# Block phase: the second feed-forward's output goes through the token buffer, with the store and hand-over synchronisation reworked

A Trainium2 kernel in raw Bass, reviewed for correctness before it was run.

## The reference

~~~python
import numpy as np
import jax
import jax.numpy as jnp
def _softmax(x, axis=-1):
    return jax.nn.softmax(x, axis=axis)
def _gelu(x):
    return jax.nn.gelu(x, approximate=True)
def _silu(x):
    return jax.nn.silu(x)
def _sigmoid(x):
    return jax.nn.sigmoid(x)
def _layernorm(x, axis=-1, eps=1e-05):
    m = jnp.mean(x, axis=axis, keepdims=True)
    v = jnp.var(x, axis=axis, keepdims=True)
    return (x - m) / jnp.sqrt(v + eps)
def _scatter_add(tgt, idx, src, axis=0):
    return tgt.at[idx].add(src)
def _segment_sum(src, seg, n):
    return jax.ops.segment_sum(src, seg, n)
kernel_name = 'mk_hybrid_d1_jaxref_r4_552907'
def setup_inputs(seed: int=0):
    np.random.seed(seed)
    _w = jnp.asarray
    def _L0_attn_a_setup():
        import jax, jax.numpy as jnp
        import numpy as np
        B, L, D = (2, 512, 256)
        H = 16
        DH = D // H
        FACTOR = 0.6
        U = max(1, min(L, int(FACTOR * L)))
        def _split_heads(x):
            b, l, d = x.shape
            return x.reshape(b, l, H, DH).transpose(0, 2, 1, 3)
        key = jax.random.key(seed)
        ks = jax.random.split(key, 9)
        s = 0.02
        return {'x': jax.random.normal(ks[0], (B, L, D), dtype=jnp.float32), 'Wq': jax.random.normal(ks[1], (D, D), dtype=jnp.float32) * s, 'bq': jnp.zeros((D,), dtype=jnp.float32), 'Wk': jax.random.normal(ks[2], (D, D), dtype=jnp.float32) * s, 'bk': jnp.zeros((D,), dtype=jnp.float32), 'Wv': jax.random.normal(ks[3], (D, D), dtype=jnp.float32) * s, 'bv': jnp.zeros((D,), dtype=jnp.float32), 'Wo': jax.random.normal(ks[4], (D, D), dtype=jnp.float32) * s, 'bo': jnp.zeros((D,), dtype=jnp.float32)}
    _L0_attn_a_in = _L0_attn_a_setup()
    def _L0_attn_b_setup():
        import jax, jax.numpy as jnp
        import numpy as np
        D_MODEL = 256
        N_HEADS = 16
        D_K = D_MODEL // N_HEADS
        D_HID = 4 * D_MODEL
        GATE_TEMP = 16.0
        RMS_EPS = 1e-06
        LN_EPS = 1e-05
        def _rmsnorm(x, scale):
            norm = jnp.sqrt(jnp.sum(x * x, axis=-1, keepdims=True))
            rms = norm / np.sqrt(x.shape[-1]).astype(np.float32)
            return x / (rms + RMS_EPS) * scale
        def _silu(x):
            return x * jax.nn.sigmoid(x)
        def _gla(x, wq, wk, wv, wg1, bg1, wg2, bg2, wog, bog, wo):
            xb = jnp.swapaxes(x, 0, 1)
            B, T, C = xb.shape
            H, dk = (N_HEADS, D_K)
            q = (xb @ wq.T).reshape(B, T, H, dk)
            k = (xb @ wk.T).reshape(B, T, H, dk)
            v = (xb @ wv.T).reshape(B, T, H, dk)
            gate_hidden = _silu(xb @ wg1.T + bg1)
            alpha = jax.nn.sigmoid((gate_hidden @ wg2.T + bg2) / GATE_TEMP).reshape(B, T, H, dk)
            qT, kT, vT, aT = (jnp.moveaxis(a, 1, 0) for a in (q, k, v, alpha))
            S0 = jnp.zeros((B, H, dk, dk), xb.dtype)
            def step(S, qkva):
                q_t, k_t, v_t, a_t = qkva
                S = a_t[..., None] * S + k_t[..., :, None] * v_t[..., None, :]
                o_t = jnp.einsum('bhk,bhkv->bhv', q_t, S)
                return (S, o_t)
            S_final, oT = jax.lax.scan(step, S0, (qT, kT, vT, aT))
            o = jnp.moveaxis(oT, 0, 1)
            mu = jnp.mean(o, axis=-1, keepdims=True)
            var = jnp.mean((o - mu) ** 2, axis=-1, keepdims=True)
            o = (o - mu) / jnp.sqrt(var + LN_EPS)
            o = o.reshape(B, T, H * dk)
            out_gate = _silu(xb @ wog.T + bog)
            out = o * out_gate @ wo.T
            return (jnp.swapaxes(out, 0, 1), S_final)
        def _reference_tuple_inner(x, scale1, scale2, wq, wk, wv, wg1, bg1, wg2, bg2, wog, bog, wo, w_gate, w_up, w_down):
            attn_out, new_cache = _gla(_rmsnorm(x, scale1), wq, wk, wv, wg1, bg1, wg2, bg2, wog, bog, wo)
            x = x + attn_out
            normed = _rmsnorm(x, scale2)
            ffn = _silu(normed @ w_gate.T) * (normed @ w_up.T) @ w_down.T
            x = x + ffn
            return (x, new_cache)
        key = jax.random.key(seed)
        ks = jax.random.split(key, 20)
        s = 0.02
        def w(k, shape):
            return jax.random.normal(k, shape, dtype=jnp.float32) * s
        inp = {'x': jax.random.normal(ks[0], (512, 4, D_MODEL), dtype=jnp.float32), 'scale1': jnp.ones((D_MODEL,), jnp.float32), 'scale2': jnp.ones((D_MODEL,), jnp.float32), 'wq': w(ks[1], (D_MODEL, D_MODEL)), 'wk': w(ks[2], (D_MODEL, D_MODEL)), 'wv': w(ks[3], (D_MODEL, D_MODEL)), 'wg1': w(ks[4], (16, D_MODEL)), 'bg1': jnp.zeros((16,), jnp.float32), 'wg2': w(ks[5], (D_MODEL, 16)), 'bg2': jnp.zeros((D_MODEL,), jnp.float32), 'wog': w(ks[6], (D_MODEL, D_MODEL)), 'bog': jnp.zeros((D_MODEL,), jnp.float32), 'wo': w(ks[7], (D_MODEL, D_MODEL)), 'w_gate': w(ks[8], (D_HID, D_MODEL)), 'w_up': w(ks[9], (D_HID, D_MODEL)), 'w_down': w(ks[10], (D_MODEL, D_HID))}
        return inp
    _L0_attn_b_in = _L0_attn_b_setup()
    def _L0_ffn_setup():
        import jax, jax.numpy as jnp
        import numpy as np
        IN_F, OUT_F, BLOCK, NBLK = (256, 1024, 64, 16)
        TOPK = NBLK // 4
        key = jax.random.key(seed)
        ks = jax.random.split(key, 7)
        s = 1.0 / np.sqrt(IN_F)
        s2 = 1.0 / np.sqrt(OUT_F)
        return {'x': jax.random.normal(ks[0], (4, 1024, IN_F), jnp.float32), 'router_w': jax.random.uniform(ks[1], (NBLK, IN_F), jnp.float32, -s, s), 'router_b': jax.random.uniform(ks[2], (NBLK,), jnp.float32, -s, s), 'w1': jax.random.uniform(ks[3], (OUT_F, IN_F), jnp.float32, -s, s), 'b1': jax.random.uniform(ks[4], (OUT_F,), jnp.float32, -s, s), 'w2': jax.random.uniform(ks[5], (IN_F, OUT_F), jnp.float32, -s2, s2), 'b2': jax.random.uniform(ks[6], (IN_F,), jnp.float32, -s2, s2)}
    _L0_ffn_in = _L0_ffn_setup()
    _d = {'L0_attn_a_x': _L0_attn_a_in['x'], 'L0_attn_a_Wq': _L0_attn_a_in['Wq'], 'L0_attn_a_bq': _L0_attn_a_in['bq'], 'L0_attn_a_Wk': _L0_attn_a_in['Wk'], 'L0_attn_a_bk': _L0_attn_a_in['bk'], 'L0_attn_a_Wv': _L0_attn_a_in['Wv'], 'L0_attn_a_bv': _L0_attn_a_in['bv'], 'L0_attn_a_Wo': _L0_attn_a_in['Wo'], 'L0_attn_a_bo': _L0_attn_a_in['bo'], 'L0_attn_b_scale1': _L0_attn_b_in['scale1'], 'L0_attn_b_scale2': _L0_attn_b_in['scale2'], 'L0_attn_b_wq': _L0_attn_b_in['wq'], 'L0_attn_b_wk': _L0_attn_b_in['wk'], 'L0_attn_b_wv': _L0_attn_b_in['wv'], 'L0_attn_b_wg1': _L0_attn_b_in['wg1'], 'L0_attn_b_bg1': _L0_attn_b_in['bg1'], 'L0_attn_b_wg2': _L0_attn_b_in['wg2'], 'L0_attn_b_bg2': _L0_attn_b_in['bg2'], 'L0_attn_b_wog': _L0_attn_b_in['wog'], 'L0_attn_b_bog': _L0_attn_b_in['bog'], 'L0_attn_b_wo': _L0_attn_b_in['wo'], 'L0_attn_b_w_gate': _L0_attn_b_in['w_gate'], 'L0_attn_b_w_up': _L0_attn_b_in['w_up'], 'L0_attn_b_w_down': _L0_attn_b_in['w_down'], 'L0_ffn_router_w': _L0_ffn_in['router_w'], 'L0_ffn_router_b': _L0_ffn_in['router_b'], 'L0_ffn_w1': _L0_ffn_in['w1'], 'L0_ffn_b1': _L0_ffn_in['b1'], 'L0_ffn_w2': _L0_ffn_in['w2'], 'L0_ffn_b2': _L0_ffn_in['b2']}
    _x0 = _d['L0_attn_a_x']
    _d['L0_attn_a_x'] = jax.random.normal(jax.random.fold_in(jax.random.key(seed), 1), (8, 512, 256), dtype=_x0.dtype)
    del _x0
    return _d
def reference(L0_attn_a_x, L0_attn_a_Wq, L0_attn_a_bq, L0_attn_a_Wk, L0_attn_a_bk, L0_attn_a_Wv, L0_attn_a_bv, L0_attn_a_Wo, L0_attn_a_bo, L0_attn_b_scale1, L0_attn_b_scale2, L0_attn_b_wq, L0_attn_b_wk, L0_attn_b_wv, L0_attn_b_wg1, L0_attn_b_bg1, L0_attn_b_wg2, L0_attn_b_bg2, L0_attn_b_wog, L0_attn_b_bog, L0_attn_b_wo, L0_attn_b_w_gate, L0_attn_b_w_up, L0_attn_b_w_down, L0_ffn_router_w, L0_ffn_router_b, L0_ffn_w1, L0_ffn_b1, L0_ffn_w2, L0_ffn_b2):
    def _L0_attn_a_ref(x, Wq, bq, Wk, bk, Wv, bv, Wo, bo):
        import jax, jax.numpy as jnp
        import numpy as np
        B, L, D = (2, 512, 256)
        H = 16
        DH = D // H
        FACTOR = 0.6
        U = max(1, min(L, int(FACTOR * L)))
        def _split_heads(x):
            b, l, d = x.shape
            return x.reshape(b, l, H, DH).transpose(0, 2, 1, 3)
        b, l, _ = x.shape
        scale = 1.0 / jnp.sqrt(jnp.asarray(DH, dtype=x.dtype))
        q = _split_heads(x @ Wq + bq)
        k = _split_heads(x @ Wk + bk)
        v = _split_heads(x @ Wv + bv)
        scores = jnp.einsum('bhqd,bhkd->bhqk', q, k) * scale
        sparsity = scores.max(axis=-1) - scores.mean(axis=-1)
        _, top_idx = jax.lax.top_k(sparsity, U)
        q_sel = jnp.take_along_axis(q, top_idx[..., None], axis=2)
        scores_sel = jnp.einsum('bhud,bhkd->bhuk', q_sel, k) * scale
        attn = jax.nn.softmax(scores_sel, axis=-1)
        out_sel = jnp.einsum('bhuk,bhkd->bhud', attn, v)
        bi = jnp.arange(b)[:, None, None]
        hi = jnp.arange(H)[None, :, None]
        out = jnp.zeros_like(q).at[bi, hi, top_idx].set(out_sel)
        out = out.transpose(0, 2, 1, 3).reshape(b, l, D)
        return out @ Wo + bo
    def _L0_attn_b_ref(x, scale1, scale2, wq, wk, wv, wg1, bg1, wg2, bg2, wog, bog, wo, w_gate, w_up, w_down):
        import jax, jax.numpy as jnp
        import numpy as np
        D_MODEL = 256
        N_HEADS = 16
        D_K = D_MODEL // N_HEADS
        D_HID = 4 * D_MODEL
        GATE_TEMP = 16.0
        RMS_EPS = 1e-06
        LN_EPS = 1e-05
        def _rmsnorm(x, scale):
            norm = jnp.sqrt(jnp.sum(x * x, axis=-1, keepdims=True))
            rms = norm / np.sqrt(x.shape[-1]).astype(np.float32)
            return x / (rms + RMS_EPS) * scale
        def _silu(x):
            return x * jax.nn.sigmoid(x)
        def _gla(x, wq, wk, wv, wg1, bg1, wg2, bg2, wog, bog, wo):
            xb = jnp.swapaxes(x, 0, 1)
            B, T, C = xb.shape
            H, dk = (N_HEADS, D_K)
            q = (xb @ wq.T).reshape(B, T, H, dk)
            k = (xb @ wk.T).reshape(B, T, H, dk)
            v = (xb @ wv.T).reshape(B, T, H, dk)
            gate_hidden = _silu(xb @ wg1.T + bg1)
            alpha = jax.nn.sigmoid((gate_hidden @ wg2.T + bg2) / GATE_TEMP).reshape(B, T, H, dk)
            qT, kT, vT, aT = (jnp.moveaxis(a, 1, 0) for a in (q, k, v, alpha))
            S0 = jnp.zeros((B, H, dk, dk), xb.dtype)
            def step(S, qkva):
                q_t, k_t, v_t, a_t = qkva
                S = a_t[..., None] * S + k_t[..., :, None] * v_t[..., None, :]
                o_t = jnp.einsum('bhk,bhkv->bhv', q_t, S)
                return (S, o_t)
            S_final, oT = jax.lax.scan(step, S0, (qT, kT, vT, aT))
            o = jnp.moveaxis(oT, 0, 1)
            mu = jnp.mean(o, axis=-1, keepdims=True)
            var = jnp.mean((o - mu) ** 2, axis=-1, keepdims=True)
            o = (o - mu) / jnp.sqrt(var + LN_EPS)
            o = o.reshape(B, T, H * dk)
            out_gate = _silu(xb @ wog.T + bog)
            out = o * out_gate @ wo.T
            return (jnp.swapaxes(out, 0, 1), S_final)
        def _reference_tuple_inner(x, scale1, scale2, wq, wk, wv, wg1, bg1, wg2, bg2, wog, bog, wo, w_gate, w_up, w_down):
            attn_out, new_cache = _gla(_rmsnorm(x, scale1), wq, wk, wv, wg1, bg1, wg2, bg2, wog, bog, wo)
            x = x + attn_out
            normed = _rmsnorm(x, scale2)
            ffn = _silu(normed @ w_gate.T) * (normed @ w_up.T) @ w_down.T
            x = x + ffn
            return (x, new_cache)
        return _reference_tuple_inner(x, scale1, scale2, wq, wk, wv, wg1, bg1, wg2, bg2, wog, bog, wo, w_gate, w_up, w_down)[0]
    def _L0_ffn_ref(x, router_w, router_b, w1, b1, w2, b2):
        import jax, jax.numpy as jnp
        import numpy as np
        IN_F, OUT_F, BLOCK, NBLK = (256, 1024, 64, 16)
        TOPK = NBLK // 4
        x_shape = x.shape
        xf = x.reshape(-1, IN_F)
        n = xf.shape[0]
        prob = jax.nn.softmax(xf @ router_w.T + router_b, axis=-1)
        _, idx = jax.lax.top_k(prob, TOPK)
        mask = jnp.zeros((n, NBLK), bool).at[jnp.arange(n)[:, None], idx].set(True)
        w1b = w1.reshape(NBLK, BLOCK, IN_F)
        b1b = b1.reshape(NBLK, BLOCK)
        h = jnp.einsum('nd,ibd->nib', xf, w1b) + b1b
        h = jnp.where(mask[:, :, None], h, jnp.zeros((), h.dtype))
        h = jax.nn.relu(h)
        w2b = w2.reshape(IN_F, NBLK, BLOCK)
        y = jnp.einsum('nib,dib->nd', jnp.where(mask[:, :, None], h, 0.0), w2b) + b2
        return y.reshape(x_shape)
    x = L0_attn_a_x
    x = x + _L0_attn_a_ref(_layernorm(x, axis=-1), L0_attn_a_Wq, L0_attn_a_bq, L0_attn_a_Wk, L0_attn_a_bk, L0_attn_a_Wv, L0_attn_a_bv, L0_attn_a_Wo, L0_attn_a_bo)
    x = x + _L0_ffn_ref(_layernorm(x, axis=-1), L0_ffn_router_w, L0_ffn_router_b, L0_ffn_w1, L0_ffn_b1, L0_ffn_w2, L0_ffn_b2)
    x = x + _L0_attn_b_ref(_layernorm(x, axis=-1), L0_attn_b_scale1, L0_attn_b_scale2, L0_attn_b_wq, L0_attn_b_wk, L0_attn_b_wv, L0_attn_b_wg1, L0_attn_b_bg1, L0_attn_b_wg2, L0_attn_b_bg2, L0_attn_b_wog, L0_attn_b_bog, L0_attn_b_wo, L0_attn_b_w_gate, L0_attn_b_w_up, L0_attn_b_w_down)
    x = x + _L0_ffn_ref(_layernorm(x, axis=-1), L0_ffn_router_w, L0_ffn_router_b, L0_ffn_w1, L0_ffn_b1, L0_ffn_w2, L0_ffn_b2)
    return x
_drawn_inputs = setup_inputs
def setup_inputs(seed=0):
    import zlib
    import numpy as np
    out = dict(_drawn_inputs(seed))
    spreads = {'L0_attn_a_bq': (0.0, 0.356),
     'L0_attn_a_bk': (0.0, 2.0),
     'L0_attn_a_bv': (0.0, 0.1),
     'L0_attn_a_bo': (0.0, 0.1),
     'L0_attn_b_scale1': (1.0, 0.6),
     'L0_attn_b_scale2': (1.0, 0.6),
     'L0_attn_b_bg1': (0.0, 2.0),
     'L0_attn_b_bg2': (0.0, 2.0),
     'L0_attn_b_bog': (0.0, 0.772)}
    factors = {'L0_attn_a_Wk': 3.14,
     'L0_attn_a_Wv': 6.974,
     'L0_attn_b_wg1': 59.454,
     'L0_attn_b_wg2': 51.196,
     'L0_attn_b_w_gate': 2.972,
     'L0_attn_b_w_up': 2.969,
     'L0_attn_b_w_down': 2.964,
     'L0_ffn_b1': 4.953}
    for name, (base, spread) in spreads.items():
        noise = np.random.default_rng([zlib.crc32(name.encode()), seed]).standard_normal(out[name].shape)
        drawn = base * np.exp(spread * noise) if base else spread * noise
        out[name] = jnp.asarray(drawn.astype(out[name].dtype))
    for name, factor in factors.items():
        out[name] = (out[name] * factor).astype(out[name].dtype)
    return out
~~~

## The kernel before

This version passed the check below.

Parts that the change does not touch are left out, as marked.

~~~python
from contextlib import ExitStack
import concourse.bass as bass
from concourse import mybir
ALU = mybir.AluOpType
ACT = mybir.ActivationFunctionType
AX_X = mybir.AxisListType.X
F32 = mybir.dt.float32
F32R = mybir.dt.float32r
BF16 = mybir.dt.bfloat16
P = 128
B, L, D = 8, 512, 256
H, DH = 16, 16
NC = D // P
NT = L // P
HU = P // DH
NPAIR = HU // 2
NMS = NPAIR * NT
HG = 4
OR = DH + 1
KEEP = max(1, min(L, int(0.6 * L)))
DROP = L - KEEP
ROUNDS = -(-DROP // 8)
PADS = ROUNDS * 8 - DROP
BIG = 3.0e38
GONE = -3.2e38
LN_EPS = 1e-5
QS = 0.25
PASSES = ((0, 0), (0, 1), (1, 0))
VZ_STRIDE = 1160
PT_BUFS = 4
DVE_LINKS = 18
DVE_LINKS_B = 50
TASKS = [["V", "X0", "X1", "Q", "K", "O0", "mean", "mx", "O1"],
         ["V", "Q", "K", "O0", "mean", "mx", "O1"]]
TASKS_FIRST = ["X0", "X1", "Q0", "K0", "mean0", "Q1", "K1", "mean1", "V", "mx"]
AT = {"V": 1, "X0": 3, "X1": 4, "Q": 6, "K": 7, "O0": 8, "mean": 9, "mx": 13, "O1": 15}
SCORES_AT = [1, 1, 2, 1, 1, 2, 1, 1, 2, 1, 1, 2, 0, 0, 0, 0]
# ... lines 38 to 42 left out
def per_batch(kinds):
    return sum(t in kinds for g in (0, 1) for t in TASKS[g])
def constant_wait(eng, const):
    eng.wait_ge(const["ready"], const["count"])
class Link:
    def __init__(self, eng, sem, const):
        self.eng, self.sem, self.const, self.base, self.n = eng, sem, const, 0, 0
    def __call__(self, ins, alone=False):
# ... lines 51 to 62 left out
def attention(nc, ctx, dram, sb, ps, sem, const):
# ... lines 64 to 127 left out
    NPRO = len(TASKS_FIRST)
    NTASK = sum(map(len, TASKS))
# ... lines 130 to 132 left out
    def sp(eng):
        ld = lambda out, in_, s: eng.dma_start(out, in_).then_inc(s, 16)
        ld(x_in[:, :, :], dram["x"][0].rearrange("(t p) c -> p t c", p=P), x_loaded)
        for n, name in enumerate(("Wq", "Wk", "Wo")):
# ... lines 137 to 182 left out
    def pool(eng):
# ... lines 184 to 195 left out
        with eng.Fori(0, B - 1) as b:
            eng.wait_ge(xn_ready, b + 1)
            g.dma_start(x_in[:, :, :], dram["x_tiles"][:, bass.ts(b + 1, NT), :]).then_inc(x_next, 16)
            power(b + 1)
    def dve(eng):
# ... lines 201 to 224 left out
        link(v.tensor_scalar(bq[:, :], bq[:, :], QS, None, ALU.mult))
        v.tensor_scalar(bkL[:, :], bk[:, :], float(L), None, ALU.mult).then_inc(w_ready, 1)
        def layer_norm(i):
            if isinstance(i, int):
# ... lines 229 to 236 left out
            link(last)
            v.tensor_scalar(ve[:, :], mv[:, :, 1], LN_EPS, None, ALU.add).then_inc(var_ready, 1)
        def normalise(i):
            eng.wait_ge(rstd_ready, i + 1)
# ... lines 241 to 312 left out
        def step(b, g, last):
# ... lines 314 to 316 left out
            for m in range(NMS):
# ... lines 318 to 324 left out
                for t in todo:
# ... lines 326 to 330 left out
                    elif t[0] == "X":
                        split_x(int(t[1]), 2 * (b + 1) + int(t[1]))
                    elif t in "QK":
                        low("QK".index(t), u + 2, g)
                    elif t[0] == "O":
                        outputs(b, g, int(t[1]), no)
                    elif t == "mx":
                        maxima(u + 1, no, 1 - g)
# ... lines 339 to 348 left out
        eng.wait_ge(sp_in, 16)
        link(v.tensor_scalar(race[:, PADS:], spars[:, ::-1], -1.0, None, ALU.mult))
        for _ in range(ROUNDS):
            link(v.max(top8[:, :], race[:, :]))
            link(v.match_replace(race[:, :], top8[:, :], race[:, :], GONE))
        v.tensor_scalar(sel[:, :], race[:, PADS:][:, ::-1], GONE, None,
                        ALU.not_equal).then_inc(sel_ready, 1)
        eng.wait_ge(selT_done, 1)
        v.tensor_copy(selT[:, :, :], bank[0][:, :].rearrange("p (t r) -> p t r", t=NT)).then_inc(selT_ready, 1)
        return link
    def act(eng):
        a = nc.scalar
        a.dma_start(bq[:, :], dram["bq"]).then_inc(w_in, 16)
        a.dma_start(bk[:, :], dram["bk"]).then_inc(w_in, 16)
        def x_out(c, no):
            eng.wait_ge(task_done, no + 1)
            a.activation(xT[:, c, :], misc[:, :], ACT.Copy).then_inc(xT_ready, 1)
        def high(which, w, g, no):
            bias = (bq, bk)[which]
            eng.wait_ge(task_done, no + 1)
            if which == 0 and not (isinstance(w, int) and w == 0):
                for j in range(NPAIR):
                    eng.wait_ge(st_in[j], 16 * 12 * w)
# ... lines 372 to 385 left out
        eng.wait_ge(w_ready, 1)
        x_out(0, 0)
        x_out(1, 1)
        for w in range(2):
            high(0, w, w, TASKS_FIRST.index(f"Q{w}"))
            high(1, w, w, TASKS_FIRST.index(f"K{w}"))
            mean_out(w, TASKS_FIRST.index(f"mean{w}"))
        def step(b, g, last):
            u = 2 * b + g
            todo = tasks_of(last, g)
            for m in range(NMS):
                exps(u, m)
                for t in todo:
# ... lines 399 to 401 left out
                    if t[0] == "X":
                        x_out(int(t[1]), no)
                    elif t in "QK":
                        high("QK".index(t), u + 2, g, no)
                    elif t == "mean":
                        mean_out(g, no)
                    elif t[0] == "O":
                        o_out(u, int(t[1]))
        with eng.Fori(0, B - 1) as b:
            step(b, 0, False)
# ... lines 412 to 414 left out
    def pe(eng):
# ... lines 416 to 450 left out
        def scores(n, i, buf):
            j, qt = divmod(i, NT)
            if not (isinstance(n, int) and n == 0):
                eng.wait_ge(max_done, n)
            for e in range(2):
# ... lines 456 to 474 left out
        eng.wait_ge(init_done, 5)
        eng.wait_ge(const["ready"], const["count"])
        eng.wait_ge(w_ready, 1)
        eng.wait_ge(stage_free, 3)
# ... lines 479 to 503 left out
        def step(b, g, last):
# ... lines 505 to 507 left out
            for m in range(NMS):
# ... lines 509 to 515 left out
                if m < NMS - 1:
                    eng.wait_ge(exp_done, NMS * u + m + 1)
                    scores_T(m + 1, g)
                elif not (last and g == 1):
                    eng.wait_ge(exp_done, NMS * u + m + 1)
                    eng.wait_ge(m_in, 64 * (u + 2))
# ... lines 522 to 539 left out
        def task(b, last, g, t):
# ... lines 541 to 562 left out
            elif t[0] == "X":
                if t == "X0":
                    eng.wait_ge(xn_ready, b + 2)
                x_task(int(t[1]))
            elif t in "QK":
                eng.wait_ge(xT_split, 2 * (b + 2))
# ... lines 569 to 575 left out
            else:
                gr = int(t[1])
                eng.wait_ge(oT_ready, 2 * u + gr + 2)
                o_task(gr)
# ... lines 580 to 589 left out
    return locals()
def project(nc, dram, sb, ps, sem, const, A):
    xi = [A["x_in"], sb("x_in2", [P, NT, D], F32)]
    om = [A["xn"], sb("xn2", [P, NT, D], F32)]
    hi = [A["xT_hi"], sb("xT_hi2", [P, NC, L], F32R)]
    lo = [A["xT_lo"], sb("xT_lo2", [P, NC, L], F32R)]
    oa, selT, bo_all, w_o, ident = A["oa"], A["selT"], A["bo_all"], A["w_o"], const["ident"]
    x_in, x_biased = sem("p_x_in"), sem("p_x_biased")
    masked, tr_done, hi_ready, lo_ready = sem("p_masked"), sem("p_tr_done"), sem("p_hi"), sem("p_lo")
    prod_done, x1_ready, x1_out = sem("p_prod"), sem("p_x1_ready"), sem("p_x1_out")
    def sp(eng):
        with eng.Fori(0, B // 2) as i:
            eng.wait_ge(x1_out, 32 * (i + 1))
            for p in range(2):
                eng.dma_start(xi[p][:, :, :], dram["x_tiles"][:, bass.ts(2 * i + p, NT), :]).then_inc(x_in, 16)
            for p in range(2):
                eng.wait_ge(x1_ready, 2 * i + p + 1)
                eng.dma_start(dram["x1_tiles"][:, bass.ts(2 * i + p, NT), :], xi[p][:, :, :]).then_inc(x1_out, 16)
        eng.wait_ge(x1_out, 32 + 16 * B)
    def pool(eng):
        with eng.Fori(0, B // 2) as i:
            for p in range(2):
                eng.wait_ge(x_in, 32 * (i + 1))
                nc.gpsimd.tensor_tensor(xi[p][:, :, :], xi[p][:, :, :],
                                        bo_all[:, :].unsqueeze(1).to_broadcast([P, NT, D]),
                                        ALU.add).then_inc(x_biased, 1)
    def dve(eng):
        v = nc.vector
        v.memset(const["tiny"][:, 0:1], 0.0).then_inc(x1_out, 32)
        with eng.Fori(0, B // 2) as i:
            for p in range(2):
                b = 2 * i + p
                v.tensor_tensor(om[p][:, :, :].rearrange("p t (h d) -> p t h d", h=H),
                                oa[:, bass.ts(b, NT), :].rearrange("p t (h d) -> p t h d", h=H),
                                selT[:, :, bass.ts(b, H)].unsqueeze(3).to_broadcast([P, NT, H, DH]),
                                ALU.mult).then_inc(masked, 1)
            for p in range(2):
# ... lines 627 to 631 left out
            for p in range(2):
# ... lines 633 to 635 left out
                for k in range(2):
                    rows = xi[p][:, 2 * k:2 * k + 2, :]
                    last = v.tensor_tensor(rows, ps[:, 4 + 2 * p + k, :].rearrange("p (t c) -> p t c", t=2),
                                           rows, ALU.add)
                last.then_inc(x1_ready, 1)
    def act(eng):
# ... lines 642 to 669 left out
PB = L // 8
NBLK = L // PB
T8 = B
NE, TOPK = 16, 4
HID = 1024
NM = HID // P
OFF = 2.0 ** 100
UNDER = -103.0
RMS_EPS = 1e-6
GATE_TEMP = 16.0
NOUT = 9
# ... lines 681 to 685 left out
MERGED = ["g.T", "g.m0", "f0.ln", "g.m1", "f0.T", "g.m2", "f0.rt", "f0.lg", "g.m3", "f0.mk", *steps("f0.m", 7),
# ... lines 687 to 689 left out
          "f1.m4", "og", "o.mean", "o.ln", "f1.m5", "f1.m6", "o.T", "o.wo", "o.rms", "f1.m7", "f1.end", "o.x"]
assert [n for n in MERGED if n in STREAM0] == STREAM0 and [n for n in MERGED if n not in STREAM0] == STREAM1
def block_part(nc, dram, sb, ps, sem, const):
    ident, minus_half, plus_half = const["ident"], const["minus_half"], const["plus_half"]
    def two(name, shape):
        return [sb(f"{name}{i}", shape, F32R) for i in range(2)]
# ... lines 696 to 704 left out
    x = [sb(f"x{s}", [P, NT, D], F32) for s in range(2)]
    tok = [sb(f"tok{s}", [P, NT, D], F32) for s in range(2)]
    xT = [two(f"xT_b{s}", [P, NC, L]) for s in range(2)]
    hf = [[sb(f"hf{s}{k}", [P, L], F32) for k in range(2)] for s in range(2)]
# ... lines 709 to 735 left out
    F = [site("ffn0", *ffn_kinds), site("ffn1", *ffn_kinds)]
    Z = site("z", "var", "rstd", "ss", "rn", "ghs", "out", "cv", "og", "ogb", "ogs", *tr_kinds)
    R = site("rec", "kd", "pr", "hs", "w")
    O = site("o", "os", "ot", "var", "rs", "wo", *tr_kinds)
    G = site("g", "dm", "pd", "xy", "ss", "rn", "gate", "silu", "up", "hh", "hl", "dn", "out", *tr_kinds)
    ACC = [0, 4]
    RING = [2, 6]
    x_in, x_out = sem("b_x_in"), sem("b_x_out")
    stage_in = [sem(f"b_stage_in{k}") for k in range(2)]
    stage_hi, stage_lo = sem("b_stage_hi"), sem("b_stage_lo")
    small_in, b_init = sem("b_small_in"), sem("b_init")
    b_cleared = sem("b_cleared")
    dve_link = sem("b_dve_link")
    pieces = []
    for name, ws in (("w1", w1), ("w_gate", w_gate), ("w_up", w_up)):
        for c in range(NC):
            pieces.append((dram[name][c * P:(c + 1) * P, :], HID, [t[:, c, :] for t in ws]))
    for name, ws in (("w2", w2), ("w_down", w_down)):
        for k in range(2):
            rows = dram[name][k * NM // 2 * P:(k + 1) * NM // 2 * P, :].rearrange("(m p) n -> p m n", p=P)
            pieces.append((rows, HID, [t[:, k * NM // 2:(k + 1) * NM // 2, :] for t in ws]))
    for name, ws in (("wq", w_q), ("wk", w_k), ("wv", w_v), ("wog", w_og), ("wo", w_o)):
        pieces.append((dram[name].rearrange("(c p) n -> p c n", p=P), NC * D, [t[:, :, :] for t in ws]))
    for name, ws in (("rw", w_r), ("wg1", w_g1)):
        pieces.append((dram[name].rearrange("(c p) n -> p c n", p=P), NC * NE, [t[:, :, 0:NE] for t in ws]))
    pieces.append((dram["wg2"], D, [t[0:NE, :] for t in w_g2]))
    def staged(n):
        src, cols, ws = pieces[n]
        rows = ws[0].shape[0]
        v = stage[n % 2][0:rows, 0:cols]
        if len(ws[0].shape) == 3:
            v = v.rearrange("p (m n) -> p m n", m=ws[0].shape[1])
        return v
    small = [(b1[:, :], "b1"), (bg2[:, :], "bg2"), (s1[:, :], "s1"), (s2[:, :], "s2"), (rb[:, :], "rb"), (bg1[:, :], "bg1")]
    NSMALL = len(small) + 2
    def sp(eng):
        def ld(out, in_, s):
            eng.dma_start(out, in_).then_inc(s, 16)
        eng.wait_ge(*const["a_done"])
        for n, (src, _, _) in enumerate(pieces):
            if n >= 2:
                eng.wait_ge(stage_lo, n - 1)
            ld(staged(n), src, stage_in[n % 2])
            if n == 1:
                for out, name in small:
                    ld(out, dram[name], small_in)
                ld(b2_all[:, :], dram["b2"].partition_broadcast(P), small_in)
                ld(bog_all[:, :], dram["bog"].partition_broadcast(P), small_in)
        def load(i):
            for e in range(2):
                ld(x[0][e * PB:(e + 1) * PB, :, :], dram["x1_blocks"][e, bass.ts(i, PB), :, :], x_in)
        def store(j):
            eng.wait_ge(F[1]["out"], j + 1)
            for e in range(2):
                ld(dram["out_blocks"][e, bass.ts(j, PB), :, :], x[1][e * PB:(e + 1) * PB, :, :], x_out)
        load(0)
        with eng.Fori(1, NBLK) as i:
            eng.wait_ge(G["xy"], i)
            load(i)
            store(i - 1)
        store(NBLK - 1)
        eng.wait_ge(x_out, 32 * NBLK)
    def pool(eng):
        g = nc.gpsimd
        eng.wait_ge(*const["a_done"])
        g.memset(expand[:, :], OFF).then_inc(b_init, 1)
        g.memset(head_sum[:, :], 1.0).then_inc(b_init, 1)
        n = 2
        hs3 = head_sum[:, :].rearrange("p (h d) -> p h d", h=HU)
        for out, base, pattern, mult in (
                (expand[:, :], 0, [[1, HID]], -HID // NE), (expand[:, :], HID // NE - 1, [[-1, HID]], HID // NE),
                (hs3, 0, [[-DH, HU], [0, DH]], 1), (hs3, DH - 1, [[DH, HU], [0, DH]], -1)):
            eng.wait_ge(b_init, n)
            g.affine_select(out=out, in_=out, compare_op=ALU.is_ge, fill=0.0, base=base, pattern=pattern,
                            channel_multiplier=mult).then_inc(b_init, 1)
            n += 1
        for n, (_, _, ws) in enumerate(pieces):
            eng.wait_ge(stage_hi, n + 1)
            g.tensor_tensor(ws[1], staged(n), ws[0].bitcast(F32), ALU.subtract).then_inc(stage_lo, 1)
        def power(src, dst, half, wait, done, i):
            eng.wait_ge(wait, i + 1)
            g.tensor_tensor(dst, src, half, ALU.pow).then_inc(done, 1)
        def std(s, S, i):
            power(ve[s][:, :], rstd[s][:, :], minus_half[:, 0:NT], S["var"], S["rstd"], i)
        def ffn_ln(i, s):
            std(s, F[s], i)
            eng.wait_ge(F[s]["src"], i + 1)
            g.tensor_tensor(x[s][:, :, :], x[s][:, :, :], b2_all[:, :].unsqueeze(1).to_broadcast([P, NT, D]),
                            ALU.add).then_inc(F[s]["biased"], 1)
        def rec(i, t):
            if t == 1:
                eng.wait_ge(Z["cv"], NOUT * (i + 1))
            for c in range(NC):
                eng.wait_ge(R["pr"], 2 * T8 * i + 2 * (t - 1) + c + 1)
                keys = kT[:, c, 0:PB * t].rearrange("p (s n) -> p s n", s=t)
                decay = aT[:, c, PB * t:PB * (t + 1)].unsqueeze(1).to_broadcast([P, t, PB])
                g.tensor_tensor(keys, keys, decay, ALU.mult).then_inc(R["kd"], 1)
        def out_rms(i):
            power(ve[0][:, :], rstd[0][:, :], plus_half[:, 0:NT], G["ss"], G["rn"], i)
        def hand_over(i):
            if not (isinstance(i, int) and i == 0):
                eng.wait_ge(x_out, 32 * i)
            g.tensor_tensor(x[1][:, :, :], x[0][:, :, :], y[:, :, :], ALU.add).then_inc(G["xy"], 1)
        def low_h(i, s, m, S, done):
            eng.wait_ge(S[done], NM * i + m + 1)
            hi, lo = h[s][m % 2]
            g.tensor_tensor(lo[:, :], hf[s][m % 2][:, :], hi[:, :].bitcast(F32), ALU.subtract).then_inc(S["hl"], 1)
        parts = {"f0.ln": lambda i: ffn_ln(i, 0), "f1.ln": lambda j: ffn_ln(j, 1), "z.ln": lambda i: std(0, Z, i),
                 "z.rms": lambda i: power(ve[0][:, :], rstd[0][:, :], plus_half[:, 0:NT], Z["ss"], Z["rn"], i),
                 "o.rms": out_rms, "o.x": hand_over}
        for t in range(T8 - 1):
            parts[f"rec{t}"] = lambda i, t=t: rec(i, t + 1)
        for m in range(NM):
            parts[f"f0.m{m}"] = lambda i, m=m: low_h(i, 0, m, F[0], "relu")
            parts[f"f1.m{m}"] = lambda j, m=m: low_h(j, 1, m, F[1], "relu")
            parts[f"g.m{m}"] = lambda j, m=m: low_h(j, 1, m, G, "hh")
        run(eng, parts)
    def run(eng, parts, link=None, per=0):
        for name in STREAM0:
            if name in parts:
                parts[name](0)
        with eng.Fori(1, NBLK) as i:
            if link:
                link.enter(i - 1, per)
            for name in MERGED:
                if name in parts:
                    parts[name](i if name in STREAM0 else i - 1)
            if link:
                link.leave(NBLK - 1)
        for name in STREAM1:
            if name in parts:
                parts[name](NBLK - 1)
    def dve(eng):
        v = nc.vector
        link = Link(eng, dve_link, const)
        eng.wait_ge(*const["a_done"])
        for t in (*w_r, *w_g1):
            v.memset(t[:, :, :].bitcast(F32), 0.0)
        for t in (*w_g2, *gT):
            v.memset(t[:, :].bitcast(F32), 0.0)
        for s in range(2):
            v.memset(maskT[s][:, :], 0.0)
            last = v.memset(lg[s][:, :, 0:TOPK], BIG)
        last.then_inc(b_cleared, 1)
        eng.wait_ge(small_in, 16 * NSMALL)
        link(v.tensor_scalar(bg2[:, :], bg2[:, :], 1.0 / GATE_TEMP, None, ALU.mult))
        def layer_norm(i, s, out, S):
            for t in range(NT):
                last = v.bn_stats(stat[s][:, t, :], x[s][:, t, :])
            link(last, alone=True)
            for t in range(NT):
                last = v.bn_aggr(mv[s][:, t, :], stat[s][:, t, :])
            link(last)
            v.tensor_scalar(ve[s][:, :], mv[s][:, :, 1], LN_EPS, None, ALU.add).then_inc(S["var"], 1)
            eng.wait_ge(S["rstd"], i + 1)
            for t in range(NT):
                last = v.tensor_scalar(out[:, t, :], x[s][:, t, :], mv[s][:, t, 0:1], rstd[s][:, t:t + 1],
                                       ALU.subtract, ALU.mult)
            return last
        def rms_norm(i, squares, out, S):
            link(v.tensor_tensor(squares, y[:, :, :], y[:, :, :], ALU.mult))
            v.tensor_reduce(ve[0][:, :], squares, AX_X, ALU.add).then_inc(S["ss"], 1)
            eng.wait_ge(S["rn"], i + 1)
            link(v.tensor_scalar(ve[0][:, :], rstd[0][:, :], float(D) ** -0.5, RMS_EPS, ALU.mult, ALU.add))
            link(v.reciprocal(rinv[:, :], ve[0][:, :]))
            for t in range(NT):
                last = v.tensor_scalar(out[:, t, :], y[:, t, :], rinv[:, t:t + 1], None, ALU.mult)
            last.then_inc(S["src"], 1)
        def low(i, s, S, scale=None):
            for c in range(NC):
                eng.wait_ge(S["hi"], NC * i + c + 1)
                v.scalar_tensor_tensor(xT[s][1][:, c, :], ps[:, RING[s] + c, :],
                                       1.0 if scale is None else scale[:, c:c + 1],
                                       xT[s][0][:, c, :].bitcast(F32), ALU.mult, ALU.subtract).then_inc(S["lo"], 1)
        def add_down(i, s, S):
            eng.wait_ge(S["dm"], NM * (i + 1))
            for k in range(2):
                rows = x[s][:, 2 * k:2 * k + 2, :]
                last = v.tensor_tensor(rows, ps[:, ACC[s] + k, :].rearrange("p (t c) -> p t c", t=2), rows, ALU.add)
            return last
        def ffn_ln(i, s):
            if s == 0:
                eng.wait_ge(x_in, 32 * (i + 1))
            layer_norm(i, s, tok[s], F[s]).then_inc(F[s]["src"], 1)
        def choose(i, s):
            S = F[s]
            eng.wait_ge(S["lg"], i + 1)
            logits = ps[:, RING[s] + 1, 0:NT * NE].rearrange("p (t e) -> p t e", t=NT)
            link(v.tensor_reduce(lmax[s][:, :], logits, AX_X, ALU.max))
            link(v.tensor_tensor(lg[s][:, :, TOPK:], logits, lmax[s][:, :].unsqueeze(2).to_broadcast([P, NT, NE]),
                                 ALU.subtract))
            link(v.tensor_scalar(lg[s][:, :, TOPK:], lg[s][:, :, TOPK:], UNDER, None, ALU.max), alone=True)
            for t in range(NT):
                last = v.max(top8[s][:, t, :], lg[s][:, t, :])
            link(last, alone=True)
            for t in range(NT):
                last = v.match_replace(lg_out[s][:, t, :], top8[s][:, t, :], lg[s][:, t, :], GONE)
            link(last)
            v.tensor_scalar(mask[s][:, :, :], lg_out[s][:, :, TOPK:], GONE, 1.0, ALU.is_equal,
                            ALU.subtract).then_inc(S["mk"], 1)
        def f0_end(i):
            eng.wait_ge(F[0]["biased"], i + 1)
            link(add_down(i, 0, F[0]))
        def g_end(j):
            eng.wait_ge(G["xy"], j + 1)
            link(add_down(j, 1, G))
        def f1_end(j):
            eng.wait_ge(F[1]["biased"], j + 1)
            add_down(j, 1, F[1]).then_inc(F[1]["out"], 1)
        def gate_in(i):
            eng.wait_ge(Z["cv"], NOUT * i + 1)
            g_in = hf[0][0][0:NE, :]
            link(v.tensor_copy(gT[0][0:NE, :], g_in))
            v.tensor_tensor(gT[1][0:NE, :], g_in, gT[0][0:NE, :].bitcast(F32), ALU.subtract).then_inc(Z["ghs"], 1)
        def product(i, s):
            t, c = divmod(s, NC)
            if t:
                eng.wait_ge(R["kd"], 2 * (T8 - 1) * i + s - 1)
            if s >= 2:
                eng.wait_ge(R["hs"], 2 * T8 * i + s - 1)
            v.tensor_tensor(pr[c][:, 0:PB * (t + 1)].rearrange("p (s n) -> p s n", n=PB),
                            kT[:, c, 0:PB * (t + 1)].rearrange("p (s n) -> p s n", n=PB),
                            qT[:, c, PB * t:PB * (t + 1)].unsqueeze(1).to_broadcast([P, t + 1, PB]),
                            ALU.mult).then_inc(R["pr"], 1)
        def rec(i, t):
            if t == 0:
                eng.wait_ge(Z["cv"], NOUT * (i + 1))
                product(i, 0)
            for s in (2 * t, 2 * t + 1):
                if s + 1 < 2 * T8:
                    product(i, s + 1)
                c = s % NC
                eng.wait_ge(R["hs"], 2 * T8 * i + s + 1)
                bank = ps[:, RING[0] + c, 0:PB * (t + 1)]
                out = oT[:, c, PB * t:PB * (t + 1)]
                if t == 0:
                    v.tensor_tensor(out, bank, vT[:, c, 0:PB], ALU.mult).then_inc(R["w"], 1)
                    continue
                v.tensor_tensor(w[:, 0:PB * (t + 1)], bank, vT[:, c, 0:PB * (t + 1)], ALU.mult).then_inc(R["w"], 1)
                eng.wait_ge(R["w"], 2 * T8 * i + s + 1)
                last = v.tensor_reduce(out, w[:, 0:PB * (t + 1)].rearrange("p (s n) -> p n s", n=PB), AX_X, ALU.add)
                if s < 2 * T8 - 1:
                    link(last)
                else:
                    last.then_inc(O["os"], 1)
        def og_out(i):
            eng.wait_ge(O["os"], i + 1)
            for k in range(2):
                eng.wait_ge(Z["og"], 2 * i + k + 1)
                last = v.tensor_tensor(og[:, 2 * k:2 * k + 2, :],
                                       ps[:, ACC[0] + k, :].rearrange("p (t c) -> p t c", t=2),
                                       bog_all[:, :].unsqueeze(1).to_broadcast([P, 2, D]), ALU.add)
            last.then_inc(Z["ogb"], 1)
        tokh = tok[0][:, :, :].rearrange("p t (h d) -> p (t h) d", d=DH)
        def o_mean(i):
            for k in range(2):
                eng.wait_ge(O["ot"], 2 * i + k + 1)
                last = v.tensor_reduce(mu[:, 2 * k * H:2 * (k + 1) * H],
                                       ps[:, ACC[0] + k, :].rearrange("p (g d) -> p g d", d=DH), AX_X, ALU.add)
            link(last)
            link(v.tensor_scalar(mu[:, :], mu[:, :], 1.0 / DH, None, ALU.mult))
            for k in range(2):
                part = slice(2 * k * H, 2 * (k + 1) * H)
                last = v.tensor_tensor(tokh[:, part, :], ps[:, ACC[0] + k, :].rearrange("p (g d) -> p g d", d=DH),
                                       mu[:, part].unsqueeze(2).to_broadcast([P, 2 * H, DH]), ALU.subtract)
            link(last)
        def o_ln(i):
            sqh = sq_rows.rearrange("p t (h d) -> p (t h) d", d=DH)
            link(v.tensor_tensor(sqh, tokh, tokh, ALU.mult))
            link(v.tensor_reduce(var[:, :], sqh, AX_X, ALU.add))
            v.tensor_scalar(var[:, :], var[:, :], 1.0 / DH, LN_EPS, ALU.mult, ALU.add).then_inc(O["var"], 1)
            eng.wait_ge(Z["ogs"], i + 1)
            link(v.tensor_tensor(tok[0][:, :, :], tok[0][:, :, :], og, ALU.mult))
            eng.wait_ge(O["rs"], i + 1)
            link(v.reciprocal(rs[:, :], rs[:, :]))
            link(v.scalar_tensor_tensor(mu[:, :], var[:, :], -0.5, rs[:, :], ALU.mult, ALU.mult))
            link(v.tensor_tensor(mu[:, :], mu[:, :], rs[:, :], ALU.mult))
            link(v.scalar_tensor_tensor(rs[:, :], mu[:, :], 1.5, rs[:, :], ALU.add, ALU.mult))
            v.tensor_tensor(tokh, tokh, rs[:, :].unsqueeze(2).to_broadcast([P, NT * H, DH]),
                            ALU.mult).then_inc(O["src"], 1)
        def o_add(i):
            for k in range(2):
                eng.wait_ge(O["wo"], 2 * i + k + 1)
                rows = y[:, 2 * k:2 * k + 2, :]
                last = v.tensor_tensor(rows, ps[:, ACC[0] + k, :].rearrange("p (t c) -> p t c", t=2), rows, ALU.add)
            link(last)
        def o_rms(i):
            if not (isinstance(i, int) and i == 0):
                eng.wait_ge(F[1]["tr"], NC * i)
            rms_norm(i, sq_rows, tok[1], G)
        def gated(j, m):
            eng.wait_ge(G["silu"], NM * j + m + 1)
# ... lines 1028 to 1034 left out
        parts = {"f0.ln": lambda i: ffn_ln(i, 0), "f0.T": lambda i: low(i, 0, F[0]), "f0.lg": lambda i: choose(i, 0),
                 "f0.end": f0_end, "z.ln": lambda i: link(layer_norm(i, 0, y, Z)),
                 "z.rms": lambda i: rms_norm(i, tok[0][:, :, :], tok[0], Z), "z.T": lambda i: low(i, 0, Z, s1),
                 "z.o0": gate_in, "og": og_out, "o.mean": o_mean, "o.ln": o_ln, "o.T": lambda i: low(i, 0, O),
                 "o.wo": o_add, "o.rms": o_rms, "g.T": lambda j: low(j, 1, G, s2),
# ... lines 1040 to 1048 left out
    def act(eng):
        a = nc.scalar
        eng.wait_ge(*const["a_done"])
        eng.wait_ge(b_cleared, 1)
        for n, (_, _, ws) in enumerate(pieces):
            eng.wait_ge(stage_in[n % 2], 16 * (n // 2 + 1))
            a.activation(ws[0], staged(n), ACT.Copy).then_inc(stage_hi, 1)
        def high(i, s, S, scale=None):
            for c in range(NC):
                eng.wait_ge(S["tr"], NC * i + c + 1)
                out, src = xT[s][0][:, c, :], ps[:, RING[s] + c, :]
                if scale is None:
                    a.activation(out, src, ACT.Copy).then_inc(S["hi"], 1)
                else:
# ... lines 1063 to 1115 left out
    def pe(eng):
        t_ = nc.tensor
        def transposed(i, s, S):
            eng.wait_ge(S["src"], i + 1)
            for c in range(NC):
                for t in range(NT):
                    last = t_.transpose(ps[:, RING[s] + c, t * P:(t + 1) * P], tok[s][:, t, c * P:(c + 1) * P],
                                        ident[:, :])
                last.then_inc(S["tr"], 1)
        def channels(bank, ws, m, s, close=True):
# ... lines 1126 to 1131 left out
            return last
        def rows(ws, done):
            for t in range(NT):
                n = 0
                for c in range(NC):
                    for a, k in PASSES:
                        last = t_.matmul(ps[:, ACC[0] + t // 2, (t % 2) * D:(t % 2 + 1) * D],
                                         xT[0][a][:, c, t * P:(t + 1) * P], ws[k][:, c, :],
                                         start=n == 0, stop=n == NC * len(PASSES) - 1)
# ... lines 1141 to 1143 left out
        def down(i, s, m, ws, S):
            eng.wait_ge(S["hl"], NM * i + m + 1)
            for t in range(NT):
                for n, (a, k) in enumerate(PASSES):
                    last = t_.matmul(ps[:, ACC[s] + t // 2, (t % 2) * D:(t % 2 + 1) * D],
                                     h[s][m % 2][a][:, t * P:(t + 1) * P], ws[k][:, m, :],
                                     start=m == 0 and n == 0 and t % 2 == 0,
# ... lines 1151 to 1155 left out
        def logits(i, s):
            constant_wait(eng, const)
            eng.wait_ge(F[s]["lt"], i + 1)
            for t in range(NT):
# ... lines 1160 to 1195 left out
        def rec(i, t):
            for s in (2 * t, 2 * t + 1):
                c = s % NC
                eng.wait_ge(R["pr"], 2 * T8 * i + s + 1)
                if s >= 2:
                    eng.wait_ge(R["w"], 2 * T8 * i + s - 1)
                t_.matmul(ps[:, RING[0] + c, 0:PB * (t + 1)], head_sum[:, :], pr[c][:, 0:PB * (t + 1)],
                          start=True, stop=True).then_inc(R["hs"], 1)
            if t == T8 - 2:
                rows(w_og, Z["og"])
        def o_back(i):
            eng.wait_ge(O["os"], i + 1)
            eng.wait_ge(Z["ogb"], i + 1)
            for t in range(NT):
                for c in range(NC):
                    at = (t % 2) * D + c * P
                    last = t_.transpose(ps[:, ACC[0] + t // 2, at:at + P], oT[:, c, t * P:(t + 1) * P], ident[:, :])
                if t % 2:
                    last.then_inc(O["ot"], 1)
        def o_wo(i):
            eng.wait_ge(O["lo"], NC * (i + 1))
            rows(w_o, O["wo"])
        def gated(j, m):
            if m == 0:
# ... lines 1220 to 1249 left out
def build(nc, dram):
    ctx = ExitStack()
    with ctx:
        sb = lambda name, shape, dt: ctx.enter_context(nc.sbuf_tensor(name, shape, dt))
        sem = lambda name: ctx.enter_context(nc.semaphore(name))
        ps = ctx.enter_context(nc.psum_tensor("ps", [P, 8, 512], F32))
# ... lines 1256 to 1258 left out
        const_ready = sem("const_ready")
        tiny = sb("tiny", [P, 2], F32)
        const = {"ident": ident, "minus_half": minus_half, "plus_half": plus_half, "ready": const_ready, "count": 5, "tiny": tiny}
        arena = ExitStack()
        sb_a = lambda name, shape, dt: arena.enter_context(nc.sbuf_tensor(name, shape, dt))
        with arena:
            A = attention(nc, ctx, dram, sb_a, ps, sem, const)
            A2 = project(nc, dram, sb_a, ps, sem, const, A)
        const["a_done"] = (A2["x1_out"], 32 + 16 * B)
        second = lambda name, shape, dt: ctx.enter_context(nc.sbuf_tensor(name, shape, dt))
        BB = block_part(nc, dram, second, ps, sem, const)
# ... lines 1270 to 1276 left out
        def _(eng):
            nc.gpsimd.memset(ident[:, :], 0.0).then_inc(const_ready, 1)
            nc.gpsimd.memset(minus_half[:, :], -0.5).then_inc(const_ready, 1)
            nc.gpsimd.memset(plus_half[:, :], 0.5).then_inc(const_ready, 1)
            nc.gpsimd.memset(tiny[:, :], 0.0).then_inc(const_ready, 1)
            eng.wait_ge(const_ready, 4)
            nc.gpsimd.affine_select(out=ident[:, :], in_=ident[:, :], compare_op=ALU.not_equal, fill=1.0,
# ... lines 1284 to 1288 left out
        def _(eng):
            eng.wait_ge(const_ready, const["count"])
            A["dve"](eng)
            eng.wait_ge(A["selT_ready"], 1)
# ... lines 1293 to 1304 left out
_NAMES = {"x": "L0_attn_a_x", "Wq": "L0_attn_a_Wq", "Wk": "L0_attn_a_Wk", "Wv": "L0_attn_a_Wv", "Wo": "L0_attn_a_Wo",
# ... lines 1306 to 1311 left out
_TRANSPOSED = ("w1", "w2", "rw", "wq", "wk", "wv", "wog", "wo", "wg1", "wg2", "w_gate", "w_up", "w_down")
_COLUMNS = ("bq", "bk", "b1", "bg2", "s1", "s2")
_ONE_COLUMN = ("rb", "bg1")
def kernel(**inputs):
# ... lines 1316 to 1321 left out
    for key, name in _NAMES.items():
# ... lines 1323 to 1331 left out
        dram[key] = nc.dram_tensor(f"in_{key}_dram", a.shape, _mybir.dt.from_np(a.dtype), kind="ExternalInput").ap()
    out = nc.dram_tensor("out_dram", (B, L, D), F32, kind="ExternalOutput").ap()
    x1 = nc.dram_tensor("x1_dram", (B, L, D), F32).ap()
    dram["spars"] = nc.dram_tensor("spars_dram", (B * H, L), F32).ap()
    dram["x_tiles"] = dram["x"].rearrange("b (t p) c -> p (b t) c", p=P)
    dram["x1_tiles"] = x1.rearrange("b (t p) c -> p (b t) c", p=P)
    dram["x1_blocks"] = x1.rearrange("(t e) l c -> e l t c", e=2)
    dram["out_blocks"] = out.rearrange("(t e) l c -> e l t c", e=2)
    build(nc, dram)
    r = _run(nc, [arrays], core_ids=[0])
    return r.results[0]["out_dram"]
~~~

## The change

The final residual sum of each block is written to `tok[0]` instead of back into `x[1]`, and the output store reads `tok[0]`. `x[1]` is then free once the sum has read it, so the Pool hand-over of the next block waits on `F[1]["out"]` and no longer on the output DMA. The wait for the store moves to the next `f0.ln`, the next writer of `tok[0]`. An initial increment of 32 on `x_out` gives that wait one formula over all loop trips.

~~~diff
--- before.py
+++ after.py
@@ -786,16 +786,16 @@
                 ld(x[0][e * PB:(e + 1) * PB, :, :], dram["x1_blocks"][e, bass.ts(i, PB), :, :], x_in)
         def store(j):
             eng.wait_ge(F[1]["out"], j + 1)
             for e in range(2):
-                ld(dram["out_blocks"][e, bass.ts(j, PB), :, :], x[1][e * PB:(e + 1) * PB, :, :], x_out)
+                ld(dram["out_blocks"][e, bass.ts(j, PB), :, :], tok[0][e * PB:(e + 1) * PB, :, :], x_out)
         load(0)
         with eng.Fori(1, NBLK) as i:
             eng.wait_ge(G["xy"], i)
             load(i)
             store(i - 1)
         store(NBLK - 1)
-        eng.wait_ge(x_out, 32 * NBLK)
+        eng.wait_ge(x_out, 32 * (NBLK + 1))
     def pool(eng):
         g = nc.gpsimd
         eng.wait_ge(*const["a_done"])
         g.memset(expand[:, :], OFF).then_inc(b_init, 1)
@@ -833,9 +833,9 @@
         def out_rms(i):
             power(ve[0][:, :], rstd[0][:, :], plus_half[:, 0:NT], G["ss"], G["rn"], i)
         def hand_over(i):
             if not (isinstance(i, int) and i == 0):
-                eng.wait_ge(x_out, 32 * i)
+                eng.wait_ge(F[1]["out"], i)
             g.tensor_tensor(x[1][:, :, :], x[0][:, :, :], y[:, :, :], ALU.add).then_inc(G["xy"], 1)
         def low_h(i, s, m, S, done):
             eng.wait_ge(S[done], NM * i + m + 1)
             hi, lo = h[s][m % 2]
@@ -876,8 +876,9 @@
         for s in range(2):
             v.memset(maskT[s][:, :], 0.0)
             last = v.memset(lg[s][:, :, 0:TOPK], BIG)
         last.then_inc(b_cleared, 1)
+        v.memset(const["tiny"][:, 0:1], 0.0).then_inc(x_out, 32)
         eng.wait_ge(small_in, 16 * NSMALL)
         link(v.tensor_scalar(bg2[:, :], bg2[:, :], 1.0 / GATE_TEMP, None, ALU.mult))
         def layer_norm(i, s, out, S):
             for t in range(NT):
@@ -906,17 +907,21 @@
                 eng.wait_ge(S["hi"], NC * i + c + 1)
                 v.scalar_tensor_tensor(xT[s][1][:, c, :], ps[:, RING[s] + c, :],
                                        1.0 if scale is None else scale[:, c:c + 1],
                                        xT[s][0][:, c, :].bitcast(F32), ALU.mult, ALU.subtract).then_inc(S["lo"], 1)
-        def add_down(i, s, S):
+        def add_down(i, s, S, out=None):
+            out = out or x[s]
             eng.wait_ge(S["dm"], NM * (i + 1))
             for k in range(2):
                 rows = x[s][:, 2 * k:2 * k + 2, :]
-                last = v.tensor_tensor(rows, ps[:, ACC[s] + k, :].rearrange("p (t c) -> p t c", t=2), rows, ALU.add)
+                last = v.tensor_tensor(out[:, 2 * k:2 * k + 2, :],
+                                       ps[:, ACC[s] + k, :].rearrange("p (t c) -> p t c", t=2), rows, ALU.add)
             return last
         def ffn_ln(i, s):
             if s == 0:
                 eng.wait_ge(x_in, 32 * (i + 1))
+                if not isinstance(i, int):
+                    eng.wait_ge(x_out, 32 * i)
             layer_norm(i, s, tok[s], F[s]).then_inc(F[s]["src"], 1)
         def choose(i, s):
             S = F[s]
             eng.wait_ge(S["lg"], i + 1)
@@ -940,9 +945,9 @@
             eng.wait_ge(G["xy"], j + 1)
             link(add_down(j, 1, G))
         def f1_end(j):
             eng.wait_ge(F[1]["biased"], j + 1)
-            add_down(j, 1, F[1]).then_inc(F[1]["out"], 1)
+            add_down(j, 1, F[1], tok[0]).then_inc(F[1]["out"], 1)
         def gate_in(i):
             eng.wait_ge(Z["cv"], NOUT * i + 1)
             g_in = hf[0][0][0:NE, :]
             link(v.tensor_copy(gT[0][0:NE, :], g_in))
~~~

## The check

The check is the build for the chip, then a run in the instruction-level simulator with its race detector on. The run must end, and the outputs must be finite and agree with the reference within bounds. The ways it can end:

A. it passes
B. a data race: two accesses to the same memory (SBUF, PSUM or DRAM) that nothing orders, a PSUM bank conflict among them
C. a semaphore race: a wait that different increments can meet, or an increment or clear that is not ordered with a wait and can change what the wait sees
D. deadlock or hang: instructions wait on each other for ever, whether the build finds the cycle, the simulator stops, or the run times out
E. NaN or inf turns up in an output or on the way
F. wrong values: finite, but they differ from the reference by more than the check allows
G. a read of memory that was never written or still holds another tile's data, or an access out of bounds
H. the build refuses the kernel: no space, an operand or instruction that the hardware rules do not allow, or a check of the builder such as low-precision accumulation
I. the chip stops the program with an error

## The review, before the run

`NBLK` is 8. `run` emits STREAM0 with 0, then MERGED for trips 1 to 7 (STREAM0 with `i`, STREAM1 with `i - 1`), then STREAM1 alone with 7.

**`tok[0]`, earlier users against the new write.** Within a trip, `tok[0]` is written by `f0.ln`, `z.rms`, `o.mean` and `o.ln`. PE transposes read it. The last reader before `f1.end` is PE's transpose for `o.T`. That read increments `O["tr"]`, ACT's `high` waits on it and increments `O["hi"]`, and DVE's `low(i, 0, O)` waits on that before `f1.end`. Safe.

**`tok[0]`, store against the next writer, inside the loop.** `store(j)` reads `tok[0]` after `eng.wait_ge(F[1]["out"], j + 1)`. In trip `i`, `f0.ln` is the first `tok[0]` writer, and it now does `eng.wait_ge(x_out, 32 * i)`.
- Trip 1 needs 32, which the memset supplies.
- Trip 2 needs 64, the memset plus `store(0)`.
- Trip 7 needs 224, the memset plus `store(0)` to `store(5)`.

So `f1.end(i - 1)` in trip `i` is ordered after `store(i - 2)`, through the `f0.ln` wait of the same trip. Safe for trips 1 to 7.

**`tok[0]`, the tail after the loop.** This is the place that deserves the least trust. Trip 7 ends with `f1.end(6)` writing `tok[0]`, and SP then issues `store(6)`. DVE leaves the loop and runs STREAM1 with 7. That part holds no `f0.ln`, and its `f1.ln` calls `ffn_ln(j, 1)`, which skips the `if s == 0` branch. DVE's last `x_out` wait was therefore 224, which does not cover `store(6)`; that needs 256.

`f1_end(7)` waits on `F[1]["biased"]` and `F[1]["dm"]`, then writes all of `tok[0]`. Pool and PE raise those two, and nothing shown there waits on `x_out`. The old Pool wait on `x_out` in `hand_over` is gone, and it was the one that made `f1_end(7)` safe: `hand_over(7)` waited for 224, meaning stores 0 to 6 under the old count. SP's only `x_out` wait comes after `store(7)`.

So the two DMA reads of `store(6)` and the two DVE writes of `f1_end(7)` touch the same bytes with no happens-before edge. A whole STREAM1 separates them in time, so the values would probably be right. A detector that works on ordering should still report it.

**`x[1]`.** `hand_over(i)` waits `F[1]["out"] >= i`, raised by the last add of `f1_end(i - 1)`, which is the last reader of `x[1]`. The store no longer reads it. `f1.end` precedes `o.x` in MERGED, so there is no cycle. Safe.

**`x_out` counts.** The total is 32 + 8 × 32 = 288, and the final wait is `32 * (NBLK + 1)` = 288. `store(i - 1)` needs `F[1]["out"] >= i`, which DVE raises after its trip-`i` wait, so no later DMA can meet an earlier wait. Safe.

**Deadlock.** SP trip `i` issues `load(i)` before `store(i - 1)`. DVE trip 2 needs `load(2)`, which follows `store(0)` and needs `G["xy"] >= 2`; both come from trip 1. No cycle.

**The memset.** `tiny[:, 0:1]` with an increment of 32 copies what `project` already does on `x1_out`. No reader of `tiny` is visible in this phase, though some ACT lines are left out.

**Shapes and builder.** `tok[0]` and `x[1]` are both `[P, NT, D]` F32. `out = out or x[s]` relies on a tensor handle being truthy, a small build risk. `f1_end` had no `link` before or after, so `DVE_LINKS_B` still holds.

**Numerics.** The arithmetic is unchanged; only the destination moves.

Chances: A 0.09, B 0.82, C 0.03, D 0.01, E 0.005, F 0.01, G 0.005, H 0.025, I 0.005.

Forecast: B

## The result

The version failed with a data race.

~~~text
RaceCondition: Single-core race (core 0)
WRITE(tok0) without proper synchronization with prior op READ(tok0) that updates b_x_out to 240, but this WRITE only waited on b_x_out >= 224. The prior op is SDMA packets on HWDGE queue of SP (qSPDynamicHW) engines 0,1,2,3,4,5,6,7,8,9,10,11,12,13,14,15 (#926 on engine 0).
Prior Instruction I-456 :  SP DMACopy out=[dt.float32@out_dram_set:R[SP_tmp_454][[256, 64], [262144, 4], [1, 256]], R64[SP_bcreg1_lo:SP_bcreg1_hi]] in=[dt.float32@tok0_set:[[1024, 64], [256, 4], [1, 256]], R64[SP_bcreg1_lo:SP_bcreg1_hi]] queue=qSPDynamicHW mode=Copy oob_is_err=True cce_op=AluOpType.bypass single_packet=False ant_dge_precooked=False  update:S[b_x_out]+=16
Current Instruction I-2507 : DVE TensorTensor wait:S[ffn1_dm]>=64 out=[dt.float32@tok0_set:[[1024, 128], [1, 512]]] in=[dt.float32@ps_set+2048:[[4096, 128], [1, 512]], dt.float32@x1_set:[[1024, 128], [1, 512]]] op=AluOpType.add 
~~~

## The repair

A later version passed the same check. Against the failing version:

~~~diff
--- before.py
+++ after.py
@@ -940,18 +940,20 @@
                             ALU.subtract).then_inc(S["mk"], 1)
         def f0_end(i):
             eng.wait_ge(F[0]["biased"], i + 1)
             link(add_down(i, 0, F[0]))
         def g_end(j):
             eng.wait_ge(G["xy"], j + 1)
             link(add_down(j, 1, G))
         def f1_end(j):
             eng.wait_ge(F[1]["biased"], j + 1)
+            if isinstance(j, int):
+                eng.wait_ge(x_out, 32 * (j + 1))
             add_down(j, 1, F[1], tok[0]).then_inc(F[1]["out"], 1)
         def gate_in(i):
             eng.wait_ge(Z["cv"], NOUT * i + 1)
             g_in = hf[0][0][0:NE, :]
             link(v.tensor_copy(gT[0][0:NE, :], g_in))
             v.tensor_tensor(gT[1][0:NE, :], g_in, gT[0][0:NE, :].bitcast(F32), ALU.subtract).then_inc(Z["ghs"], 1)
         def product(i, s):
             t, c = divmod(s, NC)
             if t:
~~~

## Why

**The fault.** In this change `f1_end` writes its sum to `tok[0]`, and `store(j)` sends `tok[0]` to DRAM. Each `f1_end` after the first therefore has to follow the completion of the store before it. Inside the loop that order comes from a wait in another part, `eng.wait_ge(x_out, 32 * i)` in `ffn_ln`, under `if s == 0`. Only `f0.ln` runs it. After the loop, `run` emits `for name in STREAM1` with `parts[name](NBLK - 1)`, which has no `f0.ln`.

**The arithmetic.** `NBLK` is 8. `x_out` starts at 32 from the added `memset`, and each store adds 2 × 16.
- In trip 7, the last, `f0.ln` waits for 32 × 7 = 224. That covers the memset and `store(0)` to `store(5)`.
- `f1_end(6)` then raises `F[1]["out"]` to 7, and SP issues `store(6)`. Its first DMA takes `x_out` from 224 to 240 and its second to 256.
- DVE leaves the loop and reaches `f1_end(7)`. It waits on `F[1]["biased"]` and on `F[1]["dm"]` for 8 × 8 = 64, then writes `tok[0]`.

The message shows the same numbers. The read of `tok0` "updates b_x_out to 240", and the write "only waited on b_x_out >= 224". The write waits on `S[ffn1_dm]>=64`, which occurs only at j = 7. Its PSUM operand, `ps_set+2048`, is bank 4 (`ACC[1]`), so it is the k = 0 add.

**What ordered it before.** Formerly `hand_over(i)` on Pool held `eng.wait_ge(x_out, 32 * i)`. With no initial 32, `hand_over(7)` waited for 224, which meant stores 0 to 6. DVE inherited that order through `eng.wait_ge(G["xy"], j + 1)` in `g_end`, ahead of `f1_end(7)`. The change replaced that wait with `F[1]["out"]`, which suffices for `x[1]` but says nothing about the store. The replacement wait sits in a part that the tail does not run.

**The repair.** Two lines in `f1_end` do it: `if isinstance(j, int):` and `eng.wait_ge(x_out, 32 * (j + 1))`. Here `j` is a Python integer only in the tail call, where the wait is 32 × 8 = 256: the memset plus all of `store(0)` to `store(6)`. `store(7)` cannot help to reach 256, because it waits for the `F[1]["out"]` that this same `f1_end` raises afterwards. The wait also cannot hang: `store(6)` needs `G["xy"] >= 7`, which `hand_over(6)` raised in trip 6, and `F[1]["out"] >= 7`, which DVE raised in trip 7. In the loop `j` is `i - 1`, and 32 × (j + 1) equals the 32 × i that `f0.ln` has already awaited, so no wait is missing there.

This is a cure. The wait is on the completion of the DMAs that read the buffer, and the later version passed the same check.

**What is not at fault.** The initial 32, the final wait on `32 * (NBLK + 1)`, the `out` argument of `add_down` and the new `hand_over` wait all stand in the passing version. That pass is in the simulator: the Trainium skill's "DMA: Bandwidth & Descriptors" asks that a DMA semaphore be 0 at its first DMA use, and no run above tries the initial 32 on a chip.

**Not settled.** The report names one pair: the first DMA of `store(6)` and the k = 0 add. By the code, the second DMA and the k = 1 add lack an order too, but no run above shows them. Nor does the evidence show whether any output value would have been wrong.

## On a chip

Yes, it can do harm: if `store(6)` were still reading when `f1_end(7)` wrote, rows of block 6 in the output could hold values of block 7, and nothing in the kernel would report it. This rests on the code and on the Trainium skill's "DMA: Bandwidth & Descriptors", by which only the full completion count shows that a DMA has finished. A whole STREAM1 lies between the two, so the overlap may be rare; how rare was not run.

## The review in hindsight

The review named the fault and the letter. The deciding step was to leave the loop and trace the tail by itself: STREAM1 with 7 "holds no `f0.ln`", and `f1.ln` skips the `if s == 0` branch. From that came "DVE's last `x_out` wait was therefore 224, which does not cover `store(6)`; that needs 256." The tool reports the same 224, and its 240 is the first half of `store(6)`.

It also found what had protected the tail, the removed `x_out` wait in `hand_over`, with the right count of 224 under the old scheme. It left out the link that carried that order to DVE, the `G["xy"]` wait in `g_end`, but nothing in the conclusion depended on it. The doubt about `out = out or x[s]` came to nothing: the line stands in the version that passed.

## What to carry to other kernels

When a wait moves from one part of a software-pipelined loop to another, list which parts the prologue and the epilogue run, and check that every write to the buffer there that can follow an outstanding read is still covered by a wait. When an output is redirected to another buffer, find the wait that had protected it from the in-flight store and count that wait's value at the last trip and in the tail. A wait removed because one buffer no longer needs it may have been ordering another engine's later write through a chain of semaphores.
